# A change to a kernel

A Trainium2 kernel in raw Bass. Each change is traced through the code before it is run; then its result is given, and at the end why.

## The inputs

From the reference program:

~~~python
kernel_name = 'mk_gnn_resnorm_d4_gnn_r8_f2c5f4'
~~~

The reference program's inputs, by name, type and shape:

~~~text
x: float32 [12500, 64]
src: int32 [200000]
dst: int32 [200000]
edge_attr_64: float32 [200000, 64]
edge_type_8: int32 [200000]
edge_weight: float32 [200000]
L0_gnn_W_self: float32 [64, 64]
L0_gnn_W_neigh: float32 [64, 64]
L0_gnn_bias: float32 [64]
L1_gnn_W1: float32 [64, 64]
L1_gnn_b1: float32 [64]
L1_gnn_W2: float32 [64, 64]
L1_gnn_b2: float32 [64]
L2_gnn_W: float32 [64, 128]
L2_gnn_b: float32 [64]
L2_gnn_gamma: float32 [64]
L2_gnn_beta: float32 [64]
L3_gnn_W_self: float32 [64, 64]
L3_gnn_b_self: float32 [64]
L3_gnn_W: float32 [8, 64, 64]
L3_gnn_att_src: float32 [8, 64]
L3_gnn_att_dst: float32 [8, 64]
L3_gnn_bias: float32 [8, 64]
~~~

## The kernel

This version passes the check below. Parts that the changes do not touch are left out, as marked.

~~~python
import concourse.bass as bass
from concourse import mybir
from contextlib import ExitStack
N, E, D, R = 12500, 200000, 64, 8
P, S = 128, 8
GE = P * S
G = -(-E // GE)
EP = G * GE
Q = 4
IT = G // Q
W = 128
NW = -(-N // W)
NP = NW * W
FW = 32
BT = 7
NB = NW // BT
BC = BT * W
HB = BC // 2
TAIL = N - (NB - 1) * BC
TAIL_TILES, TAIL_ROWS = TAIL // W, TAIL % W
HROW = 72
T = EP // P
SG = G // 2
# ... lines 24 to 26 left out
H = 64
# ... lines 28 to 42 left out
def program(nc, x, src_p, dst_p, type_p, weight_p, dst_f, type_f, dst_c, dst_w, type_w, edge_attr, weights, out):
    f32, i32, i16, bf16 = mybir.dt.float32, mybir.dt.int32, mybir.dt.int16, mybir.dt.bfloat16
    ALU, ACT, AX = mybir.AluOpType, mybir.ActivationFunctionType, mybir.AxisListType
    dram = lambda n, s, d=f32: nc.dram_tensor(n, s, d, kind="Internal").ap()
    x1_d, x2_d, x3_d = dram("x1_d", (NP, D)), dram("x2_d", (NP, D)), dram("x3_d", (NP, D))
    rel_d = dram("rel_d", (NP * R, HROW))
# ... lines 49 to 52 left out
    with ExitStack() as ctx:
        sb = lambda n, s, d=f32: ctx.enter_context(nc.sbuf_tensor(n, s, d))
        ps = lambda n, s: ctx.enter_context(nc.psum_tensor(n, s, f32))
        sem = lambda n: ctx.enter_context(nc.semaphore(n))
        ident, iota = sb("ident", [128, 128]), sb("iota", [128, W])
        fine_col, node_col = sb("fine_col", [128, NP // FW]), sb("node_col", [128, NW])
        half_col = sb("half_col", [128, 2 * NW])
        rel_col = sb("rel_col", [128, R])
        wt = {n: sb("w_" + n, [128 if n == "wcat" else s[0], s[1]]) for n, s in WEIGHTS}
        wn66, wj66 = sb("wn66", [D + 2, D + 2]), sb("wj66", [D + 2, D])
        wj2, w12 = sb("wj2", [2 * D, D]), sb("w12", [2 * D, D])
        wd65, wself2 = sb("wd65", [65, D]), sb("wself2", [2 * D, D])
        sdw, brow = sb("sdw", [2 * D, 2 * R]), sb("brow", [1, HROW])
        ident_b = sb("ident_b", [HROW + 1, HROW])
        eps_col, root_table = sb("eps_col", [128, 1]), sb("root_table", [128, NS_ROOTS])
        idx = sb("idx", [P, Q, S], i32)
        gat = sb("gat", [P, Q, S, HROW])
        ea = sb("ea", [P, Q, S, D])
        msg = sb("msg", [P, 2, S, HROW])
        oh = sb("oh", [P, 2, S, W])
        dstf, edge_w, typef = [sb(n, [P, G + 1, S]) for n in ("dstf", "edge_w", "typef")]
        trip, trip_s = sb("trip", [128, T * 3]), sb("trip_s", [128, T * 3])
# ... lines 75 to 78 left out
        sum_t = sb("sum_t", [128, NP + W - FW])
        deg = sb("deg", [128, NW])
        dtab = sb("dtab", [128, NW, 2 * R])
# ... lines 82 to 87 left out
        xs, xt = sb("xs", [128, 2, BT, D]), sb("xt", [128, 2, BC])
        work = sb("work", [128, 4 * LB])
        def part_of(buf, at, *shape):
            size = 1
            for n in shape:
                size *= n
            flat, names = buf[:, at:at + size], "abc"[:len(shape)]
            return flat.rearrange(f"p ({' '.join(names)}) -> p {' '.join(names)}", **dict(zip(names, shape)))
        xd = part_of(work, 0, 2, BT, D + 1)
        ya, yb = part_of(work, 910, BT, D), part_of(work, 1358, BT, D)
# ... lines 98 to 104 stand in the diff
        pair_of = lambda buf, k, s: buf[:, k, s:s + 2, :].rearrange("p s d -> p (s d)")
        trip_flat, scan_flat = trip[0:P, :], trip_s[0:P, :]
        dtab3 = trip_s[:, :].bitcast(bf16).rearrange("p (w v c k r) -> p w v c k r", w=NW, v=2, c=2, k=3)
# ... lines 108 to 110 left out
        dst16 = scan_flat[:, 2 * T:2 * T + T // 2].bitcast(i16)
        stat_i = oh[0:SG, :, :, :].rearrange("p a s w -> p (a s w)")[:, 0:2 * GE].bitcast(i32)
# ... lines 113 to 119 stand in the diff
        edge_s, self_s, best = [work[0:CR, k * LB:(k + 1) * LB] for k in range(1, 4)]
        hre = ea[:, :, :, :].rearrange("p q s d -> p (q s d)")[:, 0:2 * S * HROW]
# ... lines 122 to 138 left out
        p_all = ps("p_all", [128, 4, 512])
        p_sum, p_tr = p_all[:, 0:2, :], p_all[:, 2:4, :]
        p_a, p_b = ps("p_a", [128, 2, 512]), ps("p_b", [128, 2, 512])
# ... lines 142 to 151 stand in the diff
        s_wload, s_const, s_vconst = sem("s_wload"), sem("s_const"), sem("s_vconst")
        s_cols, s_rows, s_win = sem("s_cols"), sem("s_rows"), sem("s_win")
        s_prep, s_patch, s_sdw = sem("s_prep"), sem("s_patch"), sem("s_sdw")
        s_key, s_keyst, s_zero = sem("s_key"), sem("s_keyst"), sem("s_zero")
# ... lines 156 to 176 left out
        NS = 6
        s_tail = sem("s_tail")
        s_xs = [sem(f"s_xs{u}") for u in range(2)]
        s_xfree = [sem(f"s_xfree{n}") for n in range(NS)]
        s_tr = {n: sem(f"s_tr{n}") for n in (0, 1, 2, 4, 5)}
        s_stage = {n: sem(f"s_stage{n}") for n in (0, 1, 2, 4, 5)}
        s_mid = {n: sem(f"s_mid{n}") for n in (1, 2, 3, 5)}
        s_act = {n: sem(f"s_act{n}") for n in (1, 2, 3, 4)}
        s_mm = [sem(f"s_mm{n}") for n in range(NS)]
        s_sqrt_in, s_sqrt = sem("s_sqrt_in"), sem("s_sqrt")
# ... lines 187 to 192 stand in the diff
        s_h, s_hc = [[sem(f"{n}{k}") for k in range(4)] for n in ("s_h", "s_hc")]
        s_sd, s_block, s_redo, s_go = sem("s_sd"), sem("s_block"), sem("s_redo"), sem("s_go")
        s_more = sem("s_more")
        s_vch, s_pch = sem("s_vch"), sem("s_pch")
        s_turn = sem("s_turn")
        every_pass = [*s_idx, *s_gat, *s_free, *s_ea, *s_hest, *s_held, s_pre, s_msg, *s_oh[0], *s_oh[1], *s_oh[2],
# ... lines 199 to 205 stand in the diff
            def __init__(self, eng, s):
                self.eng, self.s, self.n = eng, s, 0
            def start(self):
                self.eng.sem_clear(self.s)
                self.n = 0
            def add(self, ins):
                ins.then_inc(self.s, 1)
                self.n += 1
            def wait(self):
                self.eng.wait_ge(self.s, self.n)
            def __call__(self, ins):
                self.add(ins)
                self.wait()
        def wait_reg(eng, s, v):
            eng.wait_ge(s, v)
            eng.sem_inc(s_turn, 1)
        def wait_for(eng, s, v):
            if isinstance(v, int):
                eng.wait_ge(s, v)
            else:
                wait_reg(eng, s, v)
# ... lines 227 to 235 left out
        def behind_the_pass(eng, step, more=0):
# ... lines 237 to 263 left out
        def two_step(eng, first, second):
            def snap(v):
                return v if isinstance(v, int) else eng.snap(v)
            first(0, 0, 0)
            with eng.Fori(0, NI - 1) as it:
                first(it, 1, snap(it * 2 + 1))
                second(it, 0, snap(it * 2))
                first(snap(it + 1), 0, snap(it * 2 + 2))
                second(it, 1, snap(it * 2 + 1))
            first(NI - 1, 1, NB - 1)
            for u in range(2):
                second(NI - 1, u, NB - 2 + u)
        def half(t):
            return slice(D * (t % 2), D * (t % 2) + D)
        def turned_tile(u, t):
            return xt[half(t), u, (t // 2) * W:(t // 2 + 1) * W]
        def h_slot(n, t, b):
            k = t // 2 % 2 * 2 + t % 2
            per = 1 if k == 3 else 2
            return k, b * per + (t // 4 + 1 + (NB * per if n == 5 else 0))
        def rows(table, b):
            return table[bass.ds(b * BC, BC), :].rearrange("(t p) d -> p t d", p=W)
# ... lines 286 to 289 left out
        def by_tile(ap, width):
            return bc(ap.unsqueeze(2), P, S, width)
        def nodes(b, width=BC, at=0):
            return bass.ds(b * BC + at, width)
# ... lines 294 to 300 stand in the diff
            sp.dma_start(stat_i, dst_f.rearrange("(a g e) -> g a e", a=2, g=SG)).then_inc(s_load[0], 16)
# ... lines 302 to 308 left out
            for name, _ in WEIGHTS:
                sp.dma_start(wt[name][0:weights[name].shape[0], :], weights[name]).then_inc(s_wload, 16)
            sp.dma_start(wt["wcat"][D:2 * D, :], weights["wcat"]).then_inc(s_wload, 16)
            for k in range(2):
                sp.dma_start(wself2[half(k), :], weights["wself"]).then_inc(s_wload, 16)
                sp.dma_start(wj2[half(k), :], weights["wj"]).then_inc(s_wload, 16)
                sp.dma_start(w12[half(k), :], weights["w1"]).then_inc(s_wload, 16)
            sp.wait_ge(s_prep, 1)
            sp.dma_start(wn66[0:D, 0:D], weights["wn"]).then_inc(s_patch, 16)
            sp.dma_start(ident_b[HROW:HROW + 1, :], brow[0:1, :]).then_inc(s_patch, 16)
            sp.dma_start(wd65[D:D + 1, :], weights["b2"]).then_inc(s_patch, 16)
            def store_keys():
                sp.wait_ge(s_key, 1)
                sp.dma_start(sdw[D:2 * D, :], sdw[0:D, :]).then_inc(s_patch, 16)
                sp.dma_start(key_d[:, 0:G, :].rearrange(flat), src_i).then_inc(s_keyst, 16)
                sp.dma_start(dst16_d[0:EP].rearrange("(p t) -> p t", p=P), dst16).then_inc(s_keyst, 16)
            def refill(n, q, it, source):
                wait_reg(sp, s_free[q], it + (2 + IT * n))
# ... lines 327 to 332 left out
            def dense_io(n):
                r0 = (NB - 1) * BC
                def load(u, b):
                    sp.dma_start(xs[:, u, :, :], rows(X[n], b)).then_inc(s_xs[u], 16)
                def load_last():
                    load(1, NB - 1)
# ... lines 339 to 348 stand in the diff
                    sp.dma_start(out[r0:r0 + TAIL_TILES * W, :].rearrange("(t p) d -> p t d", p=W),
                                 yo[:, 1, 0:TAIL_TILES, :]).then_inc(s_yst[1], 16)
                    sp.dma_start(out[r0 + TAIL_TILES * W:N, :], yo[0:TAIL_ROWS, 1, TAIL_TILES, :])\
                        .then_inc(s_tail, 16)
                def give(u, it, b, last=False):
                    if n == 2:
# ... lines 355 to 369 stand in the diff
                    load(u, u)
                sp.wait_ge(used, 1 + credit)
                load(0, 2)
                if n == 5:
                    sp.wait_ge(used, 2 + credit)
                    load(1, 3)
                    with sp.Fori(0, NI - 2) as it:
                        for u in range(2):
                            b = it * 2 + u
                            wait_reg(sp, used, b + (3 + credit))
                            load(u, b + 4)
                            give(u, it, b)
                else:
                    with sp.Fori(0, NI - 2) as it:
                        for u in range(2):
                            b = it * 2 + u
                            wait_reg(sp, used, b + (2 + credit))
                            load(1 - u, b + 3)
                            give(u, it, b)
                    sp.wait_ge(used, NB - 2 + credit)
                    load_last()
                for b in range(NB - 4, NB):
                    give(b % 2, b // 2, b, b == NB - 1)
                if n == 2:
                    return
# ... lines 395 to 400 stand in the diff
                    if Q <= c < 2 * BODY:
# ... lines 402 to 421 left out
                if n:
                    sp.wait_ge(s_xfree[n - 1], NB + 2)
                behind_the_pass(sp, io, Q)
                if n < 2:
                    sp.sem_inc(s_table, 1)
# ... lines 427 to 432 left out
            sp.wait_ge(s_keyst, 32)
# ... lines 434 to 441 stand in the diff
            def near(k):
# ... lines 443 to 447 left out
            sp.wait_ge(s_zero, 3)
# ... lines 449 to 472 left out
            with sp.If(out_of_order(sp)):
# ... lines 474 to 492 left out
                dense_io(1)
                first_indices(2, src_p)
# ... lines 495 to 502 stand in the diff
                    dst_row(u, u)
                with sp.Fori(0, IT - 1) as it:
# ... lines 505 to 546 left out
        def _(pool):
# ... lines 548 to 584 left out
            with pool.Fori(0, NI) as it:
                for u in range(2):
                    for piece, (lo, hi) in enumerate(((0, 4), (4, BT))):
                        k, count = h_slot(5, hi - 1, it * 2 + u)
                        wait_reg(pool, s_hc[k], count + 1)
                        width = R * D // 2
# ... lines 591 to 597 left out
        def _(act):
            def square_root(n, b, k, per):
                wait_reg(act, s_sqrt_in, b * per + (roots_upto[n] + k + 1))
                if k == per - 1:
                    nc.scalar.activation(r2[:, :], r2[:, :], ACT.Sqrt, bias=eps_col[:, 0:1], scale=1.0 / D)\
                        .then_inc(s_sqrt, 1)
                else:
                    nc.scalar.activation(r1[:, :], r1[:, :], ACT.Sqrt).then_inc(s_sqrt, 1)
            act.wait_ge(s_vconst, 1)
            nc.scalar.activation(sum_t[0:D + 2, :], bc(blank[0:D + 2, :], D + 2, NP + W - FW), ACT.Copy).then_inc(s_again_exp, 1)
            def stage_in(n, width):
                def copies(it, u, b):
                    wait_reg(act, s_mm[n], b + 1)
# ... lines 611 to 613 left out
                    wait_reg(act, s_tr[n], b + 1)
                    nc.scalar.activation(xt[0:D, u, :], p_tr_flat[0:D, 0:BC], ACT.Copy).then_inc(s_stage[n], 1)
# ... lines 616 to 622 stand in the diff
            def roots(n, per):
                at = list(roots_upto).index(n)
                nc.scalar.activation(root_table[:, at:at + 1], eps_col[:, 0:1], ACT.Sqrt)
                def take(it, u, b):
                    for k in range(per):
                        square_root(n, b, k, per)
                return take
            def shared(n):
                at = list(roots_upto).index(n)
                nc.scalar.activation(root_table[:, at:at + 1], eps_col[:, 0:1], ACT.Sqrt)
# ... lines 633 to 666 left out
            def turn2(u, b):
                wait_for(act, s_mm[2], b + 1)
                wait_for(act, s_tr[2], b + 3)
                nc.scalar.activation(stage[0:D + 1, u, :], p_tr_flat[0:D + 1, 0:BC], ACT.Copy)\
                    .then_inc(s_stage[2], 1)
# ... lines 672 to 677 left out
            def layers34():
# ... lines 679 to 703 stand in the diff
                act.dma_start(above, dtab[0:64, 1:NW, :]).then_inc(s_shifted, 16)
                act.wait_ge(s_zero, 3)
# ... lines 706 to 813 left out
        def _(pe):
            pe.wait_ge(s_const, 2)
            pe.wait_ge(s_cols, 1)
            for c in range(6):
                for a in range(2):
                    at, bank = (c % 2) * G + a * SG, p_b[0:1, 0, :] if c > 3 else p_a[0:1, c // 2, :]
# ... lines 820 to 844 left out
            def transposes(n, width, src):
                for t in range(BT):
                    ins = nc.tensor.transpose(p_tr[0:width, t // 4, (t % 4) * W:(t % 4 + 1) * W], src(t), ident[:, :])
                ins.then_inc(s_tr[n], 1)
            def tile(buf, u, t, k):
# ... lines 850 to 862 stand in the diff
                        width = pair.shape[1]
                        ins = nc.tensor.transpose(turn_bank[n][u][0:width, t // 2 * W:(t // 2 + 1) * W], pair, ident[:, :])
                    ins.then_inc(s_tr[n], 1)
                return take
# ... lines 867 to 877 stand in the diff
                wait_reg(pe, s_xfree[0], b + 1)
                for t in range(BT):
                    nc.tensor.matmul(p_a[:, u, t * D:(t + 1) * D], tile(xt, u, t, D + 1), wt["ws65"][:, :],
# ... lines 881 to 883 left out
                ins.then_inc(s_mm[0], 1)
            def layer1(it, u, b):
                wait_reg(pe, s_xs[u], it * 16 + 16 * (1 + NI * 1))
                wait_reg(pe, s_stage[1], b + 1)
                transposes(1, D, lambda t: xs[:, u, t, :])
                wait_reg(pe, s_stage[1], b + 2)
# ... lines 890 to 969 left out
            def pass2(it, c):
                j, b, u = block_of(it, c)
                if j == 3:
                    wait_for(pe, s_stage[2], b + 2)
                    wait_for(pe, s_mid[2], b + 2)
                    wait_for(pe, s_block, b + (1 + NB))
# ... lines 976 to 980 left out
                    ins.then_inc(s_mm[2], 1)
                if live(c):
                    add_up_pairs(2, it, c, lambda s: pair_of(got, c % Q, s))
                if j == 1:
                    wait_for(pe, s_act[2], b + 1)
                    wait_for(pe, s_stage[2], b + 1)
# ... lines 987 to 1011 stand in the diff
                    wait_reg(pe, s_oh[3][0], cum + k + 1)
                    w = within(first + k * 2, 2 * NW - 1)
                    table = dtab3.rearrange("p w v c k r -> p (w v) (c k r)")[:, bass.ds(w, 1), :]
                    table = table.rearrange("p a e -> p (a e)")
# ... lines 1016 to 1026 left out
            def turned(to, some_wide, at, some):
                row = some_wide[:, at:at + CH, :].rearrange("p g r -> p (g r)")
                return nc.tensor.matmul(to, row, some, start=True, stop=True)
            def lay_scores(k):
# ... lines 1031 to 1033 left out
                width = H // S
# ... lines 1035 to 1070 left out
            with pe.If(out_of_order(pe)):
# ... lines 1072 to 1088 left out
                with pe.Fori(0, NI) as it:
                    for u in range(2):
                        b = pe.snap(it * 2 + u)
                        wait_reg(pe, s_act[2], b + 1)
                        wait_reg(pe, s_stage[2], b + 1)
                        transposes(2, D + 1, lambda t: xd[:, u, t, :])
                        wait_reg(pe, s_stage[2], b + 2)
                        wait_reg(pe, s_mid[2], b + 1)
                        for h, bank in ((0, p_a), (1, p_b)):
                            nc.tensor.matmul(bank[0:D, u, 0:HB], wd65[:, :], stage[0:D + 1, u, h * HB:(h + 1) * HB],
                                             start=True, stop=False)
# ... lines 1100 to 1107 stand in the diff
                    for h in range(2):
                        wait_reg(pe, s_any_acc, g * 2 + (h + 1))
                        nc.tensor.matmul(p_a[0:1, 0, 0:HE], ones_col[:, :], any_alpha, start=True, stop=True)\
                            .then_inc(s_any_sum, 1)
                sum_pass(5, HROW, lambda it, q: wait_reg(pe, s_msg, it * Q + (2 * G + q + 1)),
                         lambda q, s: msg[:, q % 2, s, :])
            def products5(it, u, b):
                wait_reg(pe, s_stage[5], b + 2)
                wait_reg(pe, s_xfree[5], b + 2)
# ... lines 1117 to 1139 left out
        def _(dve):
            ch = Chain(dve, s_vch)
            vec = nc.vector
            def first_credits():
                for q in range(Q):
                    dve.sem_inc(s_free[q], 1)
# ... lines 1146 to 1152 stand in the diff
            first_credits()
            vec.memset(eps_col[:, :], EPS_LN)
# ... lines 1155 to 1180 left out
            for table in range(3):
                first, more, before, upto_g = (wrows[:, 2 * table, :], wrows[:, 2 * table + 1, :],
# ... lines 1183 to 1202 left out
            ch(vec.tensor_reduce(out=brow[0:1, 0:D], in_=wt["rbias"][0:1, :].rearrange("a (r d) -> a d r", r=R),
                                 op=ALU.add, axis=AX.X))
            ch(vec.tensor_tensor(brow[0:1, 0:D], brow[0:1, 0:D], wt["bself"][0:1, :], ALU.add))
            dve.sem_inc(s_prep, 1)
            dve.wait_ge(s_sdw, 1)
            ch(vec.tensor_copy(sdw[0:D, :].rearrange("d (c r) -> d c r", c=2),
                               p_tr[0:D, 0, 0:2 * R].rearrange("d (r c) -> d c r", c=2)))
            def keys():
                dve.wait_ge(s_load[3], 48)
                vec.memset(typef[:, G, :], 0.0)
                ch.add(vec.tensor_copy(typef[:, 0:G, :].rearrange("p g s -> p (g s)"), type_i))
# ... lines 1214 to 1281 left out
            def layer_norm(n, b, u):
                ch(vec.tensor_reduce(out=r2[:, :], in_=ya[:, :, :], op=ALU.add, axis=AX.X))
                ch(vec.scalar_tensor_tensor(out=ya[:, :, :], in0=bc(r2[:, :].unsqueeze(2), 128, BT, D), scalar=-1.0 / D,
                                            in1=ya[:, :, :], op0=ALU.mult, op1=ALU.add))
# ... lines 1286 to 1297 stand in the diff
            yn = p_a[:, 1, 0:BT * D].rearrange("p (t d) -> p t d", t=BT)
            at_group = {}
# ... lines 1300 to 1304 left out
            def square_sum(r):
# ... lines 1306 to 1308 left out
                dve.sem_inc(s_sqrt_in, 1)
# ... lines 1310 to 1402 left out
            def pass1(it, c):
# ... lines 1404 to 1415 left out
                if j == 2:
                    wait_for(dve, s_tr[1], b + 1)
                    vec.tensor_copy(stage[0:D, u, :], p_tr_flat[0:D, 0:BC]).then_inc(s_stage[1], 1)
                if j == 6:
                    wait_for(dve, s_mm[1], b + 3)
                    loaded(1, it, c, u)
                    ch(vec.tensor_tensor(yn, bank(p_a, 0, D), xs[:, u, :, :], ALU.add))
                    dve.sem_inc(s_xfree[1], 1)
                    centre_and_square()
                if j == 7:
# ... lines 1426 to 1431 stand in the diff
                if live(c):
                    one_hots(2, it, c)
                if j == 3:
                    wait_for(dve, s_mm[2], b + 3)
                if j == 5:
                    wait_for(dve, s_mid[2], b + 3)
                if 1 <= c <= 2 * BODY:
                    ins = add_up_pairs(2, it, c)
                    if j == 2:
                        ins.then_inc(s_block, 1)
                        wait_for(dve, s_block, b + (1 + NB))
                        ch.wait()
# ... lines 1444 to 1448 left out
                if j == 0:
                    loaded(2, it, c, u)
                    wait_for(dve, s_tr[2], b + 1)
                    dv = deg[:, bass.ds(b * BT, BT)]
                    vec.tensor_copy(xd[:, u, :, D], dv)
                    vec.tensor_tensor(xd[:, u, :, 0:D], xs[:, u, :, :], bc(dv.unsqueeze(2), 128, BT, D), ALU.mult)\
                        .then_inc(s_act[2], 1)
                if j == 1:
                    wait_for(dve, s_act[2], b + 1)
                    dve.sem_inc(s_xfree[2], 1)
# ... lines 1459 to 1464 stand in the diff
            def finish(n, p):
                def residual(it, u, b):
                    ch.start()
                    wait_reg(dve, s_mm[n], b + 3)
                    wait_reg(dve, s_xs[u], it * 16 + 16 * (1 + NI * n))
                    ch(vec.tensor_tensor(ya[:, :, :], bank(p, u, D), xs[:, u, :, :], ALU.add))
                    dve.sem_inc(s_xfree[n], 1)
# ... lines 1472 to 1482 stand in the diff
                ch(vec.reciprocal(bnm[:, 3:4], bnm[:, 2:3]))
                ch(vec.tensor_tensor(bnm[:, 3:4], bnm[:, 3:4], wt["gamma"][:, :], ALU.mult))
# ... lines 1485 to 1523 stand in the diff
                for v in range(2):
                    table = dtab_v[v].rearrange("p w (c r) -> p w c r", c=2)
                    if v == 0:
                        dve.wait_ge(s_shifted, 32)
                    for part in range(3):
# ... lines 1529 to 1534 stand in the diff
            dve.wait_ge(s_table, 4)
# ... lines 1536 to 1808 left out
            vec.memset(stage[D:HROW + 1, :, :], 1.0).then_inc(s_sum[5], 1)
            def scale_self(it, u, b, behind=None, settled=None):
                ch.start()
# ... lines 1812 to 1818 stand in the diff
                dve.sem_inc(s_xfree[5], 1)
                for t in range(BT):
                    k, count = h_slot(5, t, b)
                    wait_reg(dve, s_h[k], count)
                    vec.tensor_tensor(self_h[u][:, t, :, :], h_bank[5][k].rearrange("p (r d) -> p r d", r=R),
                                      bc(self_w[:, t, :].unsqueeze(2), 128, R, D), ALU.mult)\
                        .then_inc(s_hc[k], 1)
# ... lines 1826 to 1829 left out
                wait_reg(dve, s_hc[k], count + 1)
# ... lines 1831 to 1904 left out
~~~

## The check

Each version is built for the chip and then run in the instruction-level simulator with its race detector on. The run must end, and the outputs must be finite and agree with the reference within bounds. A version can fail by a data race, a semaphore race, a deadlock, NaN or inf, wrong values, a read of memory that it has not written, or a refusal by the build. The simulator fills memory that was never written with NaN and refuses most reads of bytes that still belong to an earlier tile.

## Change 1, to the kernel above

~~~diff
--- before.py
+++ after.py
@@ -98,7 +98,7 @@
         yo, stage = part_of(work, 1806, 2, BT, D), part_of(work, 2702, 2, BC)
         r1, r2 = sb("r1", [128, BT]), sb("r2", [128, BT])
         sd, self_w = sb("sd", [128, BT, 2 * R]), sb("self_w", [128, BT, R])
-        bn, bnm = sb("bn", [D, 25, 6]), sb("bnm", [D, 6])
+        bn, bnm = sb("bn", [D, 2 * NB, 6]), sb("bnm", [D, 6])
         tight = lambda buf, n: buf[:, :, :, :].rearrange("p q s c -> p (q s c)")[:, 0:n * S * D]\
             .rearrange("p (q s d) -> p q s d", q=n, s=S)
         got, msg_d = tight(gat, Q), tight(msg, 2)
@@ -113,7 +113,7 @@
         stat_i = stat_i.rearrange("p (a e) -> p a e", a=2)
         self_h = [part_of(buf, 0, BT, R, D) for buf in (trip, trip_s)]
         self_y = [part_of(buf, BT * R * D, BT, D) for buf in (trip, trip_s)]
-        hst = sum_t[:, 0:2 * BT * R * HROW].rearrange("p (u t r c) -> p u t r c", u=2, t=BT, r=R)
+        hst = [part_of(buf, 0, BT, R, HROW) for buf in (trip_s, trip)]
         score = part_of(trip, 0, G + 2, 2, S)
         near_dst, near_type = dtab[:, :, :].rearrange("p w c -> p (w c)")[0:CR, 0:LB], trip[0:CR, 3168:3168 + LB]
         near_dst_i, near_type_i = near_dst.bitcast(i32), near_type.bitcast(i32)
@@ -142,10 +142,10 @@
         p_tr_flat = p_tr[:, :, :].rearrange("p a c -> p (a c)")
         cont = p_all[0:CR, 1:4, :].rearrange("p a c -> p (a c)")[:, 0:LB]
         numbers = p_b[0:P, 1, 512 - W:512]
-        turn_bank = {4: [p_tr[:, 0, :], p_tr[:, 1, :]], 5: [p_a[:, 0, :], p_b[:, 1, :]]}
+        turn_bank = {4: [p_tr[:, 0, :], p_tr[:, 0, :]], 5: [p_a[:, 0, :], p_b[:, 1, :]]}
         h_bank = {4: [p_a[:, 0, :], p_a[:, 1, :], p_b[:, 0, :], p_b[:, 1, :]],
                   5: [p_sum[:, 0, :], p_sum[:, 1, :], p_tr[:, 0, :], p_tr[:, 1, :]]}
-        sd_bank = [p_sum[:, k, 0:(BT + 1 - k) // 2 * 2 * R].rearrange("p (t c) -> p t c", c=2 * R) for k in range(2)]
+        sd_bank = p_tr[:, 1, 0:BT * 2 * R].rearrange("p (t c) -> p t c", c=2 * R)
         y_bank = [p_a[:, 1, 0:4 * HROW].rearrange("p (t c) -> p t c", c=HROW),
                   p_b[:, 0, 0:3 * HROW].rearrange("p (t c) -> p t c", c=HROW)]
         s_load = [sem(f"s_load{k}") for k in range(4)]
@@ -187,6 +187,7 @@
         roots_upto = {0: 0, 1: 2 * NB, 3: 3 * NB, 5: 4 * NB}
         s_y = {n: sem(f"s_y{n}") for n in (0, 1, 3, 4, 5)}
         s_yst = [sem(f"s_yst{u}") for u in range(2)]
+        s_relst = [sem(f"s_relst{u}") for u in range(2)]
         s_yfree = {n: sem(f"s_yfree{n}") for n in (0, 1, 3, 4, 5)}
         s_table = sem("s_table")
         s_bn, s_bnr = sem("s_bn"), sem("s_bnr")
@@ -199,7 +200,7 @@
                       *s_oh[3], *s_oh[5], *s_agg, *s_sum.values(), s_scan_copy, *s_drow, s_drused, s_shifted,
                       s_near, s_scores, s_laid, s_evict, s_leaky, s_gap, s_exp, s_parts, s_back, s_alpha, s_more, s_zero,
                       *s_xs, *s_xfree, *s_tr.values(), *s_stage.values(), *s_mid.values(), *s_act.values(), *s_mm,
-                      s_sqrt_in, s_sqrt, *s_y.values(), *s_yst, *s_yfree.values(), s_table, s_bn, s_bnr,
+                      s_sqrt_in, s_sqrt, *s_y.values(), *s_yst, *s_relst, *s_yfree.values(), s_table, s_bn, s_bnr,
                       *s_h, *s_hc, s_sd, s_block]
         block = ctx.enter_context(nc.Block())
         class Chain:
@@ -294,7 +295,8 @@
         X = [x, x1_d, x2_d, x2_d, x3_d, x3_d]
         Y = {0: x1_d, 1: x2_d, 3: x3_d, 5: out}
         NI = NB // 2
-        stored = {0: 0, 1: 1, 3: 2, 4: 3, 5: 4}
+        stored = {0: 0, 1: 1, 3: 2, 5: 3}
+        turn_loads = {0: 0, 1: 1, 2: 2, 3: 3, 5: 4}
         @block.sync
         def _(sp):
             flat = "p g s -> p (g s)"
@@ -339,10 +341,6 @@
                 def store(u, it, b):
                     if n in Y:
                         sp.dma_start(rows(Y[n], b), yo[:, u, :, :]).then_inc(s_yst[u], 16)
-                    elif n == 4:
-                        sp.dma_start(rel_d[bass.ds(b * BC * R, BC * R), :]
-                                     .rearrange("(t p r) c -> p t (r c)", p=W, r=R),
-                                     hst[:, u, :, :, :].rearrange("p t r c -> p t (r c)")).then_inc(s_yst[u], 16)
                 def store_last():
                     if Y.get(n) is not out:
                         return store(1, NI - 1, NB - 1)
@@ -355,15 +353,13 @@
                         return
                     wait = wait_reg if not isinstance(b, int) else (lambda e, s, v: e.wait_ge(s, v))
                     wait(sp, s_y[n], b + 1)
-                    if n == 4:
-                        wait(sp, s_act[n], b + 1)
                     if last:
                         store_last()
                     else:
                         store(u, it, b)
                     wait(sp, s_yst[u], it * 16 + 16 * (1 + NI * stored[n]))
                     sp.sem_inc(s_yfree[n], 1)
-                used, credit = (s_tr[4], 0) if n == 4 else (s_xfree[n], 2)
+                used, credit = s_xfree[n], 2
                 if n:
                     sp.wait_ge(s_xfree[n - 1], NB + 2)
                 for u in range(2):
@@ -395,6 +391,51 @@
                 if n == 5:
                     sp.wait_ge(s_tail, 16)
                 sp.sem_inc(s_table, 1)
+            def relations_io():
+                def load(u, b):
+                    sp.dma_start(xs[:, u, :, :], rows(X[3], b)).then_inc(s_xs[u], 16)
+                def keep_rows(u, it, b):
+                    wait_for(sp, s_y[3], b + 1)
+                    sp.dma_start(rows(Y[3], b), yo[:, u, :, :]).then_inc(s_yst[u], 16)
+                    wait_for(sp, s_yst[u], it * 16 + 16 * (1 + NI * stored[3]))
+                    sp.sem_inc(s_yfree[3], 1)
+                def keep_relations(u, b):
+                    wait_for(sp, s_y[4], b + 1)
+                    wait_for(sp, s_act[4], b + 1)
+                    sp.dma_start(rel_d[bass.ds(b * BC * R, BC * R), :].rearrange("(t p r) c -> p t (r c)", p=W, r=R),
+                                 hst[u].rearrange("p t r c -> p t (r c)")).then_inc(s_relst[u], 16)
+                def relations_kept(u, it):
+                    wait_for(sp, s_relst[u], it * 16 + 16)
+                    sp.sem_inc(s_yfree[4], 1)
+                sp.wait_ge(s_xfree[2], NB + 2)
+                for u in range(2):
+                    load(u, u)
+                keep_rows(0, 0, 0)
+                sp.wait_ge(s_xfree[3], 3)
+                load(0, 2)
+                def step(it, u, b):
+                    keep_rows(1 - u, it + u, b + 1)
+                    wait_for(sp, s_xfree[3], b + 4)
+                    load(1 - u, b + 3)
+                    keep_relations(u, b)
+                step(0, 0, 0)
+                step(0, 1, 1)
+                relations_kept(0, 0)
+                with sp.Fori(1, NI - 2) as it:
+                    for u in range(2):
+                        step(it, u, it * 2 + u)
+                        relations_kept(1 - u, it - 1 + u)
+                for b in range(NB - 4, NB):
+                    it, u = b // 2, b % 2
+                    if b + 3 < NB:
+                        step(it, u, b)
+                    else:
+                        if b + 1 < NB:
+                            keep_rows(1 - u, it + u, b + 1)
+                        keep_relations(u, b)
+                    relations_kept(1 - u, it - 1 + u)
+                relations_kept(1, NI - 1)
+                sp.sem_inc(s_table, 2)
             def pass_io(n):
                 def io(it, c):
                     d, q = c - Q, c % Q
@@ -434,8 +475,7 @@
             first_attributes()
             pass_io(1)
             pass_io(2)
-            dense_io(3)
-            dense_io(4)
+            relations_io()
             def dst_row(u, g):
                 sp.dma_start(drow[:, u, :], dst16_d[bass.ds(g * GE, GE)].unsqueeze(0).to_broadcast([128, GE]))\
                     .then_inc(s_drow[u], 16)
@@ -495,8 +535,8 @@
                 with sp.Fori(0, IT - 1) as it:
                     for q in range(Q):
                         refill(2, q, it, src_p)
-                for n in (2, 3, 4):
-                    dense_io(n)
+                dense_io(2)
+                relations_io()
                 first_indices(3, key_d)
                 sp.wait_ge(s_zero, 3)
                 for u in range(2):
@@ -616,7 +656,7 @@
                 return copies
             def take_turned(n, u, b):
                 pairs = BT // 2 * W
-                wait_reg(act, s_tr[n], b + 1)
+                wait_for(act, s_tr[n], b + (3 if n == 4 else 1))
                 nc.scalar.activation(xt[:, u, 0:pairs], turn_bank[n][u][:, 0:pairs], ACT.Copy)
                 nc.scalar.activation(xt[0:D, u, pairs:pairs + W], turn_bank[n][u][0:D, pairs:pairs + W], ACT.Copy)\
                     .then_inc(s_stage[n], 1)
@@ -679,25 +719,42 @@
                 act.wait_ge(s_bn, 1)
                 nc.scalar.activation(bnm[:, 2:3], bnm[:, 1:2], ACT.Sqrt, bias=eps_col[0:D, 0:1]).then_inc(s_bnr, 1)
                 act.wait_ge(s_bn, 2)
-                def scale_shift(it, u, b):
-                    wait_reg(act, s_mid[3], b + 1)
+                shared(3)
+                def scale_shift(u, b):
+                    wait_for(act, s_mm[3], b + 1)
                     nc.scalar.activation(stage[0:D, u, :], sum_t[0:D, nodes(b)], ACT.Identity,
                                          bias=bnm[:, 4:5], scale=bnm[:, 3:4]).then_inc(s_act[3], 1)
-                two_step(act, scale_shift, roots(3, 1))
-                act.wait_ge(s_zero, 1)
-                def turned(it, u, b):
-                    wait_reg(act, s_mm[4], b + 1)
+                def turned(u, b):
+                    wait_for(act, s_mm[4], b + 1)
                     take_turned(4, u, b)
-                def even_tiles(it, u, b):
-                    wait_reg(act, s_yfree[4], b + 1)
-                    for t in range(0, BT, 2):
+                def some_tiles(u, b, tiles):
+                    for t in tiles:
                         k, count = h_slot(4, t, b)
-                        wait_reg(act, s_h[k], count)
-                        nc.scalar.activation(hst[:, u, t, :, 0:D], h_bank[4][k].rearrange("p (r d) -> p r d", r=R), ACT.Copy)\
+                        wait_for(act, s_h[k], count)
+                        nc.scalar.activation(hst[u][:, t, :, 0:D], h_bank[4][k].rearrange("p (r d) -> p r d", r=R), ACT.Copy)\
                             .then_inc(s_hc[k], 1)
-                    wait_reg(act, s_hc[k], count + 1)
+                    return k, count
+                def step(u, b, more=2):
+                    if more > 1:
+                        scale_shift(u, b + 2)
+                    wait_for(act, s_yfree[4], b + 1)
+                    some_tiles(u, b, (0, 1, 2))
+                    if more:
+                        square_root(3, b + 1, 0, 1)
+                    k, count = some_tiles(u, b, (4, 5, 6))
+                    wait_for(act, s_hc[k], count + 1)
                     act.sem_inc(s_act[4], 1)
-                two_step(act, turned, even_tiles)
+                    if more:
+                        turned(1 - u, b + 1)
+                for b in range(2):
+                    scale_shift(b, b)
+                square_root(3, 0, 0, 1)
+                turned(0, 0)
+                with act.Fori(0, NI - 1) as it:
+                    for u in range(2):
+                        step(u, act.snap(it * 2 + u))
+                step(0, NB - 2, 1)
+                step(1, NB - 1, 0)
                 act.wait_ge(s_zero, 2)
                 below, above = dtab_v[1][0:64, :, :], dtab_v[1][64:128, 0:NW - 1, :]
                 act.dma_start(below, dtab[64:128, :, :]).then_inc(s_shifted, 16)
@@ -850,13 +907,13 @@
                 return buf[0:k, u, t * W:(t + 1) * W]
             def turn_rows(n):
                 def take(it, u, b):
-                    wait_reg(pe, s_xs[u], it * 16 + 16 * (1 + NI * n))
+                    wait_reg(pe, s_xs[u], it * 16 + 16 * (1 + NI * turn_loads[n]))
                     wait_reg(pe, s_stage[n], b + 1)
                     transposes(n, D, lambda t: xs[:, u, t, :])
                 return take
             def turn_pairs(n):
                 def take(it, u, b):
-                    wait_reg(pe, s_xs[u], it * 16 + 16 * (1 + NI * n))
+                    wait_reg(pe, s_xs[u], it * 16 + 16 * (1 + NI * turn_loads[n]))
                     wait_reg(pe, s_stage[n], b + 1)
                     for t in range(0, BT, 2):
                         pair = xs[:, u, t:min(t + 2, BT), :].rearrange("p t d -> p (t d)")
@@ -867,11 +924,11 @@
             def all_relations(n, u, b, lo=0, hi=BT):
                 for t in range(lo, hi):
                     k, count = h_slot(n, t, b)
-                    wait_reg(pe, s_hc[k], count)
+                    wait_for(pe, s_hc[k], count)
                     nc.tensor.matmul(h_bank[n][k], turned_tile(u, t), wt["wcat"][half(t), :], start=True, stop=True)\
                         .then_inc(s_h[k], 1)
                 if hi == BT:
-                    wait_reg(pe, s_h[k], count)
+                    wait_for(pe, s_h[k], count)
                     pe.sem_inc(s_mm[n], 1)
             def products0(it, u, b):
                 wait_reg(pe, s_stage[0], b + 2)
@@ -987,25 +1044,41 @@
                     transposes(2, D + 1, lambda t: xd[:, u, t, :])
             for take in (pass0, pass1, pass2):
                 behind_the_pass(pe, take)
-            def layer3():
-                with pe.Fori(0, NI) as it:
+            def relations():
+                def turn_hidden(u, b):
+                    wait_for(pe, s_mid[3], b + 3)
+                    wait_for(pe, s_xfree[3], b + 1)
+                    for t in range(BT):
+                        ins = nc.tensor.transpose(p_sum[:, u, t * D:(t + 1) * D], tile(stage, u, t, D), ident[0:D, 0:D])
+                    ins.then_inc(s_mm[3], 1)
+                def turn_rows3(u, b):
+                    wait_for(pe, s_y[3], b + 1)
+                    wait_for(pe, s_stage[4], b + 1)
+                    for t in range(0, BT, 2):
+                        pair = yo[:, u, t:min(t + 2, BT), :].rearrange("p t d -> p (t d)")
+                        width = pair.shape[1]
+                        ins = nc.tensor.transpose(turn_bank[4][u][0:width, t // 2 * W:(t // 2 + 1) * W], pair, ident[:, :])
+                    ins.then_inc(s_tr[4], 1)
+                def products4(u, b):
+                    wait_for(pe, s_stage[4], b + 2)
+                    wait_for(pe, s_xfree[4], b + 2)
+                    for t in range(BT):
+                        ins = nc.tensor.matmul(sd_bank[:, t, :], turned_tile(u, t), sdw[half(t), :], start=True, stop=True)
+                    ins.then_inc(s_sd, 1)
+                    all_relations(4, u, b)
+                for b in range(2):
+                    turn_hidden(b, b)
+                turn_rows3(0, 0)
+                with pe.Fori(0, NI - 1) as it:
                     for u in range(2):
                         b = pe.snap(it * 2 + u)
-                        wait_reg(pe, s_mid[3], b + 3)
-                        wait_reg(pe, s_xfree[3], b + 1)
-                        for t in range(BT):
-                            ins = nc.tensor.transpose(p_b[:, u, t * D:(t + 1) * D], tile(xt, u, t, D), ident[0:D, 0:D])
-                        ins.then_inc(s_mm[3], 1)
-            layer3()
-            def products4(it, u, b):
-                wait_reg(pe, s_stage[4], b + 2)
-                wait_reg(pe, s_xfree[4], b + 2)
-                for t in range(BT):
-                    ins = nc.tensor.matmul(sd_bank[t % 2][:, t // 2, :], turned_tile(u, t), sdw[half(t), :],
-                                           start=True, stop=True)
-                ins.then_inc(s_sd, 1)
-                all_relations(4, u, b)
-            two_step(pe, turn_pairs(4), products4)
+                        products4(u, b)
+                        turn_rows3(1 - u, b + 1)
+                        turn_hidden(u, b + 2)
+                products4(0, NB - 2)
+                turn_rows3(1, NB - 1)
+                products4(1, NB - 1)
+            relations()
             def look(t):
                 first, cnt, cum = group_windows(pe, 2, t)
                 with pe.Fori(0, cnt) as k:
@@ -1100,8 +1173,7 @@
                             ins = nc.tensor.matmul(bank[0:D, u, 0:HB], wj66[:, :], sum_t[0:D + 2, nodes(b, HB, h * HB)],
                                                    start=False, stop=True)
                         ins.then_inc(s_mm[2], 1)
-                layer3()
-                two_step(pe, turn_pairs(4), products4)
+                relations()
                 with pe.Fori(0, G) as g:
                     look(g)
                 with pe.Fori(0, G) as g:
@@ -1146,7 +1218,7 @@
                 for group, credit in ((s_xfree, 2), (s_mm, 2), (s_stage.values(), 1), (s_yfree.values(), 2)):
                     for s in group:
                         dve.sem_inc(s, credit)
-                for s in (s_tr[2], s_mid[2], s_mid[3]):
+                for s in (s_tr[2], s_tr[4], s_mid[2], s_mid[3]):
                     dve.sem_inc(s, 2)
                 for k in range(4):
                     dve.sem_inc(s_hc[k], 1)
@@ -1286,12 +1358,12 @@
                 ch(vec.tensor_tensor(yb[:, :, :], ya[:, :, :], ya[:, :, :], ALU.mult))
                 ch(vec.tensor_reduce(out=r2[:, :], in_=yb[:, :, :], op=ALU.add, axis=AX.X))
                 dve.sem_inc(s_sqrt_in, 1)
-                wait_reg(dve, s_sqrt, b * (2 if n == 0 else 1) + (roots_upto[n] + (2 if n == 0 else 1)))
+                wait_for(dve, s_sqrt, b * (2 if n == 0 else 1) + (roots_upto[n] + (2 if n == 0 else 1)))
                 ch(vec.reciprocal(r2[:, :], r2[:, :]))
-                wait_reg(dve, s_yfree[n], b + 1)
+                wait_for(dve, s_yfree[n], b + 1)
                 vec.tensor_tensor(yo[:, u, :, :], ya[:, :, :], bc(r2[:, :].unsqueeze(2), 128, BT, D), ALU.mult)\
                     .then_inc(s_y[n], 1)
-                wait_reg(dve, s_y[n], b + 1)
+                wait_for(dve, s_y[n], b + 1)
             def bank(p, u, width):
                 return p[:, u, 0:BT * width].rearrange("p (t d) -> p t d", t=BT)
             dve.wait_ge(s_load[2], 16)
@@ -1426,6 +1498,12 @@
                     square_sum(r2)
                 if j == 9:
                     normal_rows(1, 1, b, u)
+            def moments(b, last):
+                for k in range(2):
+                    width = TAIL - HB if last and k else HB
+                    ins = vec.bn_stats(out=bn[:, bass.ds(b * 2 + k, 1), :].rearrange("d a c -> d (a c)"),
+                                       in_=sum_t[0:D, nodes(b, width, k * HB)])
+                ch(ins)
             def pass2(it, c):
                 j, b, u = block_of(it, c)
                 ch.start()
@@ -1459,6 +1537,8 @@
                 if j == 4:
                     vec.tensor_copy(sum_t[0:D, nodes(b, HB)], p_a[0:D, 0, 0:HB])
                     vec.tensor_copy(sum_t[0:D, nodes(b, HB, HB)], p_b[0:D, 0, 0:HB]).then_inc(s_mid[2], 1)
+                if j == 5:
+                    moments(b, isinstance(b, int) and b == NB - 1)
             for n, width, take in ((0, D + 2, pass0), (1, D, pass1), (2, D, pass2)):
                 start_pass(n, width)
                 behind_the_pass(dve, take)
@@ -1472,11 +1552,7 @@
                     layer_norm(n, b, u)
                 return residual
             def layers34():
-                dve.wait_ge(s_mid[2], NB + 2)
                 ch.start()
-                for c in range(25):
-                    ch.add(vec.bn_stats(out=bn[:, c, :], in_=sum_t[0:D, c * (N // 25):(c + 1) * (N // 25)]))
-                ch.wait()
                 ch(vec.bn_aggr(out=bnm[:, 0:2], in_=bn[:, :, :].rearrange("d c k -> d (c k)")))
                 dve.sem_inc(s_bn, 1)
                 dve.wait_ge(s_bnr, 1)
@@ -1485,39 +1561,51 @@
                 ch(vec.tensor_tensor(bnm[:, 4:5], bnm[:, 0:1], bnm[:, 3:4], ALU.mult))
                 ch(vec.tensor_tensor(bnm[:, 4:5], wt["beta"][:, :], bnm[:, 4:5], ALU.subtract))
                 dve.sem_inc(s_bn, 1)
-                def leaky(it, u, b):
-                    wait_reg(dve, s_act[3], b + 1)
-                    vec.scalar_tensor_tensor(out=xt[0:D, u, :], in0=stage[0:D, u, :], scalar=0.01,
+                for u in range(2):
+                    ch(vec.memset(hst[u][:, :, :, D + 1:HROW], 0.0))
+                def leaky(u, b):
+                    wait_for(dve, s_act[3], b + 1)
+                    vec.scalar_tensor_tensor(out=stage[0:D, u, :], in0=stage[0:D, u, :], scalar=0.01,
                                              in1=stage[0:D, u, :], op0=ALU.mult, op1=ALU.max).then_inc(s_mid[3], 1)
-                two_step(dve, leaky, finish(3, p_b))
-                ch.start()
-                dve.wait_ge(s_y[3], NB)
-                for u in range(2):
-                    ch(vec.memset(hst[:, u, :, :, D + 1:HROW], 0.0))
-                dve.sem_inc(s_zero, 1)
-                with dve.Fori(0, NI) as it:
+                def new_rows(u, it, b):
+                    ch.start()
+                    wait_for(dve, s_mm[3], b + 3)
+                    wait_for(dve, s_xs[u], it * 16 + 16 * (1 + NI * 3))
+                    ch(vec.tensor_tensor(ya[:, :, :], bank(p_sum, u, D), xs[:, u, :, :], ALU.add))
+                    dve.sem_inc(s_xfree[3], 1)
+                    wait_for(dve, s_tr[4], b + 1)
+                    layer_norm(3, b, u)
+                def relations(u, b):
+                    ch.start()
+                    wait_for(dve, s_sd, b + 1)
+                    ch(vec.tensor_copy(sd[:, :, :], sd_bank))
+                    dve.sem_inc(s_xfree[4], 1)
+                    wait_for(dve, s_yfree[4], b + 1)
+                    table = dtab[:, bass.ds(b * BT, BT), :]
+                    ch.add(vec.tensor_copy(hst[u][:, :, :, D], sd[:, :, 0:R]))
+                    ch.add(vec.tensor_copy(table[:, :, 0:R], sd[:, :, R:2 * R]))
+                    ch(vec.tensor_tensor(sd[:, :, 0:R], sd[:, :, 0:R], sd[:, :, R:2 * R], ALU.add))
+                    ch(vec.scalar_tensor_tensor(out=table[:, :, R:2 * R], in0=sd[:, :, 0:R], scalar=0.2,
+                                                in1=sd[:, :, 0:R], op0=ALU.mult, op1=ALU.max))
+                    k, count = h_slot(4, 3, b)
+                    wait_for(dve, s_h[k], count)
+                    vec.tensor_copy(hst[u][:, 3, :, 0:D], h_bank[4][k].rearrange("p (r d) -> p r d", r=R))\
+                        .then_inc(s_hc[k], 1)
+                    wait_for(dve, s_hc[k], count + 1)
+                    dve.sem_inc(s_y[4], 1)
+                for b in range(2):
+                    leaky(b, b)
+                new_rows(0, 0, 0)
+                with dve.Fori(0, NI - 1) as it:
                     for u in range(2):
                         b = dve.snap(it * 2 + u)
-                        ch.start()
-                        wait_reg(dve, s_sd, b + 1)
-                        for k in range(2):
-                            ch.add(vec.tensor_copy(sd[:, k:BT:2, :], sd_bank[k]))
-                        ch.wait()
-                        dve.sem_inc(s_xfree[4], 1)
-                        wait_reg(dve, s_yfree[4], b + 1)
-                        for t in range(1, BT, 2):
-                            k, count = h_slot(4, t, b)
-                            wait_reg(dve, s_h[k], count)
-                            vec.tensor_copy(hst[:, u, t, :, 0:D], h_bank[4][k].rearrange("p (r d) -> p r d", r=R))\
-                                .then_inc(s_hc[k], 1)
-                        table = dtab[:, bass.ds(b * BT, BT), :]
-                        ch.add(vec.tensor_copy(hst[:, u, :, :, D], sd[:, :, 0:R]))
-                        ch.add(vec.tensor_copy(table[:, :, 0:R], sd[:, :, R:2 * R]))
-                        ch(vec.tensor_tensor(sd[:, :, 0:R], sd[:, :, 0:R], sd[:, :, R:2 * R], ALU.add))
-                        ch(vec.scalar_tensor_tensor(out=table[:, :, R:2 * R], in0=sd[:, :, 0:R], scalar=0.2,
-                                                    in1=sd[:, :, 0:R], op0=ALU.mult, op1=ALU.max))
-                        wait_reg(dve, s_hc[k], count + 1)
-                        dve.sem_inc(s_y[4], 1)
+                        leaky(u, b + 2)
+                        new_rows(1 - u, it + u, dve.snap(b + 1))
+                        relations(u, b)
+                new_rows(1, NI - 1, NB - 1)
+                relations(0, NB - 2)
+                relations(1, NB - 1)
+                dve.wait_ge(s_yfree[4], NB + 1)
                 ch.start()
                 ch(vec.memset(dtab_v[1], 0.0))
                 dve.sem_inc(s_zero, 1)
@@ -1529,6 +1617,7 @@
                         ch(vec.tensor_copy(dtab3[:, :, v, :, part, :], table))
                         if part < 2:
                             ch(vec.tensor_tensor(table, table, dtab3[:, :, v, :, part, :], ALU.subtract))
+                dve.wait_ge(s_yfree[4], NB + 2)
                 ch(vec.memset(trip_flat, 0.0))
                 dve.sem_inc(s_zero, 1)
             layers34()
@@ -1812,7 +1901,7 @@
                 wait_reg(dve, s_mid[5], b + 1)
                 for k in range(2):
                     ch.add(vec.tensor_scalar(self_w[:, k:BT:2, :], y_bank[k][:, :, D:HROW], -1.0, 1.0, ALU.mult, ALU.add))
-                wait_reg(dve, s_xs[u], it * 16 + 16 * (1 + NI * 5))
+                wait_reg(dve, s_xs[u], it * 16 + 16 * (1 + NI * turn_loads[5]))
                 for k in range(2):
                     ch.add(vec.tensor_tensor(self_y[u][:, k:BT:2, :], xs[:, u, k:BT:2, :], y_bank[k][:, :, 0:D], ALU.add))
                 ch.wait()
~~~

### Trace

1. Inventory, in diff order.
- `bn` grows from 25 to 28 chunks. `hst` moves from `sum_t` to `trip_s`/`trip`.
- `turn_bank[4]` becomes `p_tr` bank 0 for both u. `sd_bank` goes from two `p_sum` banks to `p_tr` bank 1.
- `s_relst` is new and joins `every_pass`. `stored` is renumbered and `turn_loads` is new.
- SP: layers 3 and 4 leave `dense_io`. `relations_io` replaces them in the main and redo paths.
- ACT: `take_turned` waits for b+3 when n is 4. `scale_shift`, `turned` and the tile copies merge into `step`, and `act.wait_ge(s_zero, 1)` goes.
- PE: `relations()` replaces `layer3` and `two_step(pe, turn_pairs(4), products4)`, in both paths.
- DVE: `s_tr[4]` gets credit 2 and `moments` enters pass 2. In `layers34` the `s_mid[2]` wait, the bn_stats loop and the block holding the first `s_zero` increment go. Two `s_yfree[4]` waits come.

2. Space. G = 196, T = 1568, so `trip` holds 4704 floats per partition. One `hst` half is 7·8·72 = 4032, which fits. `bn` gains 72 bytes, and `moments` reads 448 columns, or 852 − 448 = 404 at the tail: 13·896 + 852 = 12500. Whether b is an int for the last block lies in `behind_the_pass`, whose lines are left out.

3. Does `moments` read `sum_t` before it is copied? At j == 5 there is `wait_for(dve, s_mid[2], b + 3)`. With credit 2 that is met only by block b's copy, made at j == 4. Closed in the main path. The redo's DVE lines are left out and unchanged, so they cannot call the new `moments`; whether the inputs take that branch is not shown.

4. SP counts. `load(0,0)`, `load(1,1)`, `load(0,2)`, then `step` b loads b+3 after `s_xfree[3]` ≥ b+4. For b = 0 the value 4 means blocks 0 and 1 are consumed, and slot 1 is refilled with block 3. At b = 10 the load is block 13, the last. `relations_kept(1 - u, it - 1 + u)` names block b−1: b = 2 gives (1, 0), block 1; b = 13 gives (0, 6), block 12; the final call gives 13. `s_xs` now sees five layers of 7 loads per slot, and layer 5 starts at 16·(1 + 7·4). `stored[5]` = 3 matches layers 0, 1 and 3 before it. All agree.

5. Can the merged loop stall? First trip: ACT `scale_shift` 0 and 1 pass on `s_mm[3]` credit 2. Leaky 0 lifts `s_mid[3]` to 3, and PE `turn_hidden(0)` lifts `s_mm[3]` to 3. DVE `new_rows(0)` gets its root from `square_root(3, 0, 0, 1)` and gives `s_y[3]` = 1. PE `turn_rows3(0)` gives `s_tr[4]` = 3, and ACT `turned(0, 0)` gives `s_stage[4]` = 2, so PE `products4(0)` starts. ACT copies tiles 0, 1, 2, takes root 1 from `new_rows(1)`, then copies 4, 5, 6. DVE copies tile 3 in `relations(0)`.

6. Middle trip, b = 6. `new_rows(7)` needs `s_mm[3]` ≥ 10, from `turn_hidden(7)` in PE's trip 5. It needs `s_yfree[3]` ≥ 8, from storing block 5, which SP does in `step` 4. ACT's `s_yfree[4]` ≥ 7 needs block 4's relations kept, which follows SP `step` 5. Last trips: ACT `step(0, 12, 1)` takes root 13 and turns block 13, and DVE runs `new_rows(13)`, `relations(12)`, `relations(13)`. No cycle inside the block loop.

7. PSUM. `p_tr` bank 0 is rewritten after `s_stage[4]` ≥ b+1, which is ACT's copy of the previous block. `p_sum[u]` is rewritten after `s_xfree[3]`, which is DVE's read. `p_tr` bank 1 waits for `s_xfree[4]` ≥ b+2. What of writers within one engine? `turned_tile(u, t)` and `sdw[half(t), :]` start at partition 0 for even t and 64 for odd t, so seven back-to-back matmuls alternate two row tiles into one bank. The old line used `sd_bank[t % 2]`, a bank per parity. The Trainium skill's PSUM page says different row tiles may not access one bank at the same time and that such writes collide. Nothing waits between them, so this stays open as a possible bank conflict.

8. The moved `hst` against its next users. `dve.wait_ge(s_yfree[4], NB + 1)` is 15, meaning blocks 0 to 12 are kept, so `trip_s` (even blocks) is free before `dtab3` is written there. `NB + 2` = 16 frees `trip` before `vec.memset(trip_flat, 0.0)`. Ordered.

9. `s_zero`. Before, DVE incremented it three times in `layers34`: after the `hst` memsets, after `vec.memset(dtab_v[1], 0.0)`, and after `vec.memset(trip_flat, 0.0)`. The removed block contains the first, `-                dve.sem_inc(s_zero, 1)`. The new `hst` memsets are `ch(vec.memset(hst[u][:, :, :, D + 1:HROW], 0.0))` with no increment. Two are left.

10. Who waits? The ACT wait for 1 went too, but `act.wait_ge(s_zero, 2)` still stands before `act.dma_start(below, ...)` and `act.dma_start(above, ...)`. `act.wait_ge(s_zero, 3)` and `sp.wait_ge(s_zero, 3)` also stand. By hand: DVE finishes block 13, memsets `dtab_v[1]` and sets `s_zero` = 1. It enters `for v in range(2)` and at v = 0 executes `dve.wait_ge(s_shifted, 32)`. The two 16s of `s_shifted` come from ACT's DMAs, behind `s_zero` ≥ 2. The next increment to 2 is DVE's, after that loop. ACT waits for DVE and DVE for ACT.

11. Could an unseen increment supply the missing one? The old thresholds 1, 2 and 3 match the three printed DVE increments one for one. A further one would have let ACT start the shift DMAs before the `dtab_v[1]` memset. The printed lines offer none.

12. Weighing. The stall in step 10 is met on every schedule, just after the relations loop. The shared `sd_bank` is an earlier hazard, but depends on whether the alternating row tiles overlap and are seen. The redo's missing moments depend on the data. The forecast is a hang on `s_zero` and `s_shifted`.

Verdict before the run: it deadlocks (chance of passing: 4 in 100).

### Result

The version failed with a data race.

~~~text
PsumBankConflict: PSUM bank conflict (core 0): PE WRITE(p_all) and the earlier PE WRITE(p_all) both use PSUM bank 3, partitions 0-31, and nothing orders them: the earlier instruction is PE instruction #3876 and engine PE is only synchronized with PE instructions through #3875. PSUM collision: two Tensor Engine matmuls from different row tiles (stationary operands at SBUF partitions 0 and 64, tiling mode 64x128) write the same PSUM bank quadrant (partitions 0-127 and 0-127) without ordering. The PE array runs different row tiles of one tiling mode concurrently; on trn2 this is NRT error 1004 (PSUM_COLLISION) at 4 or more fp32 columns per matmul and silently wrong sums at 1-2 columns.
Prior Instruction I-12825 :  PE Matmult out=[dt.float32@p_all_set+1536:[[2048, 128], [1, 16]]] in=[dt.float32@sdw_set:[[16, 64], [1, 16]], dt.float32@xt_set:[[1792, 64], [1, 128]]] start_tensor_calc=True stop_tensor_calc=True tile_size=(64, 128) tile_position=(0, 0) 
Current Instruction I-12826 :  PE Matmult out=[dt.float32@p_all_set+1552:[[2048, 128], [1, 16]]] in=[dt.float32@sdw_set+1024:[[16, 64], [1, 16]], dt.float32@xt_set+114688:[[1792, 64], [1, 128]]] start_tensor_calc=True stop_tensor_calc=True tile_size=(64, 128) tile_position=(64, 0) 
~~~

## Trying a fix

Step 7 left this fault open: bank 3 of `p_all` is the one-bank `sd_bank`, and I-12825 and I-12826 are its tile 0 and tile 1 matmuls, from row tiles 0 and 64. The odd writes must wait for the even ones. Step 10 also found the `s_zero` deadlock behind it, so that increment is restored.

~~~diff
--- before.py
+++ after.py
@@ -1063,8 +1063,13 @@
                     wait_for(pe, s_stage[4], b + 2)
                     wait_for(pe, s_xfree[4], b + 2)
-                    for t in range(BT):
+                    for t in range(0, BT, 2):
+                        nc.tensor.matmul(sd_bank[:, t, :], turned_tile(u, t), sdw[half(t), :], start=True, stop=True)
+                    all_relations(4, u, b, 0, 1)
+                    k, count = h_slot(4, 0, b)
+                    wait_for(pe, s_h[k], count)
+                    for t in range(1, BT, 2):
                         ins = nc.tensor.matmul(sd_bank[:, t, :], turned_tile(u, t), sdw[half(t), :], start=True, stop=True)
                     ins.then_inc(s_sd, 1)
-                    all_relations(4, u, b)
+                    all_relations(4, u, b, 1)
                 for b in range(2):
                     turn_hidden(b, b)
@@ -1564,4 +1569,5 @@
                 for u in range(2):
                     ch(vec.memset(hst[u][:, :, :, D + 1:HROW], 0.0))
+                dve.sem_inc(s_zero, 1)
                 def leaky(u, b):
                     wait_for(dve, s_act[3], b + 1)
~~~

The wait on `s_h[0]` follows the tile 0 product, issued after the even score matmuls, and PE completes in order, so the odd row tile finds the bank quiet. `s_sd` still rises once per block. The tile 0 product needs only block b-1's copies, so no cycle arises. `s_zero` again reaches 1, 2 and 3. What remains is risk in left-out lines: the tail block's integer b, earlier users of `trip` and `trip_s`, and the redo's moments. Chance of passing: 77 in 100.

The patched version passed the check.

The run passes with both hunks in place, on the simulator and not on a chip. The first cures the collision: odd score products start after the even ones have completed. It gives up the back-to-back issue of the seven score products: the odd ones, and with them `s_sd`, now also wait for tile 0's relation product. The `s_zero` hunk was not run alone, so the stall it removes is traced, not shown. Whether `moments` gets an int for the last block rests on the left-out lines of `behind_the_pass`, and agreement within bounds does not by itself settle it.

## Why change 1 failed

The deciding rule is in the Trainium skill's PSUM page and in the message: two row tiles of one tiling mode may not write the same bank quadrant at once, and disjoint columns do not help. Before the change `sd_bank[t % 2]` gave each parity, and so each row tile, its own bank.

A chip would be harmed: each matmul writes 16 columns, and the page measured error 1004 at four or more.

For the second fault, traced but not shown by a run, the rule is that a wait for at least a count needs increments that add up to that count and do not themselves lie behind the wait. The removed `s_zero` increment had supplied the first of them.

The trace in hindsight. Step 7 found the exact pair and rule, then left it "open as a possible bank conflict". Step 12 made it depend on "whether the alternating row tiles overlap and are seen". The needed fact was already in step 7: "Nothing waits between them". Queue order between two TensorE writes does not separate row tiles of one tiling mode in one bank quadrant, and the check has a race detector, so the pair is certain for the first block. It also comes before the stall, which is reached only after all 14 blocks. Step 12 itself called it "an earlier hazard" and still ranked the hang first.

The stall of steps 9 to 11 follows from the printed lines, but the failing run stopped before it.

The redo's moments, which step 12 calls missing, are not supplied by the patch, which does not concern them; whether the inputs take that branch is not shown.

To carry over. When outputs that had a PSUM bank per tile parity are merged into one bank, check the start partitions of the operands: back-to-back matmuls of one tiling mode on partitions 0-63 and 64-127 are different row tiles and, with no wait on completion or explicit drain between them, collide in one bank quadrant even at disjoint columns. Treat such an unordered pair as certain, and rank it by where it stands in program order.
